# A change to a kernel

A Trainium2 kernel in raw Bass. Each change is traced through the code before it is run; then its result is given, and at the end why.

## The inputs

The reference program's inputs, by name, type and shape:

~~~text
L0_attn_x: float32 [8, 256, 256]
L0_attn_Wq: float32 [256, 256]
L0_attn_bq: float32 [256]
L0_attn_Wk: float32 [64, 256]
L0_attn_bk: float32 [64]
L0_attn_Wv: float32 [64, 256]
L0_attn_bv: float32 [64]
L0_attn_Wo: float32 [256, 256]
L0_attn_bo: float32 [256]
L0_attn_q_gain: float32 [16]
L0_ffn_router_w: float32 [8, 256]
L0_ffn_gate_w: float32 [8, 512, 256]
L0_ffn_up_w: float32 [8, 512, 256]
L0_ffn_down_w: float32 [8, 256, 512]
~~~

## The kernel

This version passes the check below. Parts that the changes do not touch are left out, as marked.

~~~python
from contextlib import ExitStack
import concourse.bass as bass
from concourse import mybir
F32, F16, BF16 = mybir.dt.float32, mybir.dt.float16, mybir.dt.bfloat16
I32 = mybir.dt.int32
ALU, ACT, AX = mybir.AluOpType, mybir.ActivationFunctionType, mybir.AxisListType
P = 128
B, S, D = 8, 256, 256
H, KVH = 16, 4
HD = D // H
E, I = 8, 512
TOP_P = 0.9
LN_EPS = 1e-5
RMS_EPS = 1.1920929e-07
NT = B * S // P
BT = 4
BLK = BT * P
KD = D // P
KI = I // P
QKVW = D + 2 * KVH * HD
QK = H + KVH
G = H // KVH
W3 = KD * I
VW = 3 * HD + 1
XS = 1024.0
WTOP = 14
TANH_C = 0.5 * 2.0 ** -WTOP / XS
H_C = 2.0 ** (-3 - 1 - 2 * WTOP - 20)
CF_C = 0.5 * 2.0 ** (3 - WTOP)
MASKED = -64.0
RANGES = {"fp": (0, 31), "wp": (3, 7), "ff": (4, 35), "ap": (8, 23), "qk": (9, 24), "a3": (10, 25), "hd": (12, 27),
          "pw": (13, 28), "os": (14, 29), "op": (15, 30), "st": (24, 35)}
CUTS = sorted({n for a, b in RANGES.values() for n in (a, b + 1) if n >= 4} | {5, 7})
RUNS = list(zip(CUTS, CUTS[1:]))
def active(n):
    return {f for f, (a, b) in RANGES.items() if a <= n <= b}
class Lane:
    def __init__(self, sem, stage, labels, extra=0):
        self.sem, self.labels = sem, labels
        self.first = RANGES[stage][0]
        self.per = len(labels)
        self.credit = self.per + extra
    def inc(self, instr, label):
        assert label in self.labels
        instr.then_inc(self.sem, 1)
    def value(self, n, label):
        return self.per * (n - self.first + 1) + self.labels.index(label) + 1
    def wait(self, eng, n, label):
        eng.wait_ge(self.sem, self.value(n, label))
BANK_USES = [
# ... lines 51 to 64 left out
USE = {"qk": 0, "op.tp": 1, "pw": 2, "sc0": 3, "fp.tp": 4, "pt0": 6, "a3": 7, "op.mm": 8, "pv0": 9, "sc1": 10,
       "fp.lg": 11, "pt1": 12}
def build(nc, d):
    with ExitStack() as ctx:
        def sb(name, shape, dt):
            return ctx.enter_context(nc.sbuf_tensor(name, shape, dt))
        def sem(name):
            return ctx.enter_context(nc.semaphore(name))
        X = sb("X", [P, NT, D], F32)
        W = sb("W", [P, E, 2, 3, W3], F16)
        room = sb("room", [P, 3 * W3], F32)
        stage = room[:, :].rearrange("p (j w) -> p j w", j=3)
        NP3 = 3 * G * P
        P32 = room[:, 0:NP3].rearrange("p (b g k) -> p b g k", b=3, g=G)
        PH, PL = (room[:, NP3 + j * NP3 // 2:NP3 + (j + 1) * NP3 // 2].bitcast(F16).rearrange(
            "p (b g k) -> p b g k", b=3, g=G) for j in range(2))
        XS16 = sb("XS16", [P, 2, 2, KD, BT, P], F16)
        HS = sb("HS", [P, 2, 2, KI, BLK], F16)
        TS = sb("TS", [P, 2, BLK], F32)
        H32 = sb("H32", [P, 2, BLK], F32)
        WT = sb("WT", [P, NT // BT, BT, E], F32)
        WTC = sb("WTC", [P, 2, BT], F32)
        MXW = sb("MXW", [P, 3], F32)
        MAW = sb("MAW", [P, 3], F32)
        PEW = sb("PEW", [P, 3], F32)
        SCW = sb("SCW", [P, 3], F32)
        GUD = sb("GUD", [P, 1], F32)
        TSC = sb("TSC", [P, E, 1], F32)
        CF = sb("CF", [P, E, 1], F32)
        RW = sb("RW", [P, KD, E], F32)
        WQKV = sb("WQKV", [P, KD, QKVW], F32)
        WO = sb("WO", [P, KD, D], F32)
        BQKV = sb("BQKV", [P, QKVW], F32)
        BO = sb("BO", [P, D], F32)
        GN = sb("GN", [P, H], F32)
        AG = sb("AG", [P, KVH, G], F32)
        SGN = sb("SGN", [P, H], F32)
        COS = sb("COS", [P, 2, HD // 2], F32)
        SIN = sb("SIN", [P, 2, HD // 2], F32)
        NSIN = sb("NSIN", [P, 2, HD // 2], F32)
        ident = sb("ident", [P, P], F32)
        ident16 = sb("ident16", [P, P], F16)
        MB = sb("MB", [P, G, P], F16)
        LOW = sb("LOW", [P, E, E], F32)
        MH = sb("MH", [P, QK], F32)
        LN = {k: (sb(f"ST{k}", [P, 6], F32), sb(f"MV{k}", [P, 2], F32), sb(f"VE{k}", [P, 1], F32),
                  sb(f"RS{k}", [P, 1], F32), sb(f"XN{k}", [P, D], F32), sb(f"XT{k}", [P, KD, P], F32))
              for k in ("f", "a")}
        NM = sb("NM", [P, 1], F32)
        EX = sb("EX", [P, E], F32)
        ES = sb("ES", [P, 1], F32)
        EC = sb("EC", [P, 1], F32)
        PR = sb("PR", [P, E], F32)
        EQ = sb("EQ", [P, E, E], F32)
        GT = sb("GT", [P, E, E], F32)
        CUM = sb("CUM", [P, E], F32)
        QKV = sb("QKV", [P, QKVW], F32)
        SQ = sb("SQ", [P, QK * HD], F32)
        SS = sb("SS", [P, QK], F32)
        MS = sb("MS", [P, QK], F32)
        RR = sb("RR", [P, QK], F32)
        QN = sb("QN", [P, QK * HD], F32)
        RA = sb("RA", [P, QK * HD], F32)
        RB = sb("RB", [P, QK, 2, HD // 2], F32)
        QS = sb("QS", [P, H, 4, HD], F16)
        KS = sb("KS", [P, KVH, 2, 4, HD], F16)
        VR = sb("VR", [P, 2, KVH, HD], F32)
        VS = sb("VS", [P, 3, 2, KVH, VW], BF16)
        QT = sb("QT", [P, 2, 2, H // 2, P], F16)
        KT = sb("KT", [P, 2, KVH, 2, 2, P], F16)
        MX = sb("MX", [P, 2, G], F32)
        NB = sb("NB", [P, 2, G], F32)
        RC = sb("RC", [P, 2 * G], F32)
        RD = sb("RD", [P, 2 * G, HD], F32)
        OB = sb("OB", [P, 2, 2, KVH, G * HD], F32)
        OS = sb("OS", [P, D], F32)
        OT = sb("OT", [P, KD, P], F32)
        GB = [ctx.enter_context(nc.psum_tensor(f"G{i}", [P, BLK], F32)) for i in range(2)]
        UB = [ctx.enter_context(nc.psum_tensor(f"U{i}", [P, BLK], F32)) for i in range(2)]
        YB = ctx.enter_context(nc.psum_tensor("YB", [P, BLK], F32))
        BA, BB, BC = (ctx.enter_context(nc.psum_tensor(f"B{c}", [P, BLK], F32)) for c in "ABC")
# ... lines 146 to 152 left out
        items = range(2)
        L = {}
        for name, stage_, labels in [
# ... lines 156 to 160 left out
            ("p_pw", "pw", ["pv"]), ("p_op", "op", ["tp", "mm"]),
            ("a_ff", "ff", [f"{s}{i}" for i in range(8) for s in ("tanh", "hi")]),
            ("a_xt", "fp", ["xt"]), ("a_rt", "fp", ["ex"]),
            ("a_wp", "wp", [f"hi{x}.{j}" for x in items for j in range(3)]),
            ("a_ap", "ap", ["xt"]), ("a_a3", "a3", ["qhi", "khi0", "khi1", "qe"]),
            ("a_hd", "hd", [f"{s}{x}.{i}" for x in items for s, c in (("e", 8), ("h", 3)) for i in range(c)]),
            ("a_op", "op", ["ot"]),
            ("v_ff", "ff", [f"{s}{i}" for i in range(8) for s in ("t", "h")]),
            ("v_y", "ff", [f"y{i}" for i in range(8)]), ("v_wc", "ff", ["wc0", "wc1"]),
            ("v_ln", "fp", ["stats", "aggr", "eps", "xn"]), ("v_sp", "fp", ["xh", "xl"]),
            ("v_rt", "fp", ["mx", "rc", "p", "eq", "gt", "cum", "wt"]),
            ("v_wp", "wp", [f"{s}{x}" for x in items for s in ("mx.0.", "mx.1.", "mx.2.", "cl", "pe", "rc", "sc", "tsc", "gu", "cf", "lo.0.", "lo.1.", "lo.2.")]),
            ("v_al", "ap", ["stats", "aggr", "eps", "xn"]),
            ("v_qk", "qk", ["qb", "ss", "ms"]),
            ("v_a3", "a3", ["qn", "rb0", "rb1", "r", "qlo", "klo0", "klo1", "ke0", "ke1"]),
            ("v_hd", "hd", ["mx0.0", "mx0.1", "nb0.0", "mx0.2", "nb0.1", "l0.0", "l0.1", "l0.2", "rc0", "rd0", "ob0",
                            "mx1.0", "mx1.1", "nb1.0", "mx1.2", "nb1.1", "l1.0", "l1.1", "l1.2"]),
            ("v_pw", "pw", ["rc", "rd", "ob"]), ("v_op", "op", ["ad"]),
            ("g_ff", "ff", [f"lo{i}" for i in range(8)]),
            ("g_ln", "fp", ["rs"]), ("g_rt", "fp", ["eq", "b", "bp"]), ("g_wp", "wp", ["ar0", "ar1"]),
            ("g_al", "ap", ["rs", "bo"]), ("g_qk", "qk", ["sq", "rr", "sg", "v1", "r1", "v2", "r2", "v3"]), ("g_a3", "a3", ["ra"]),
            ("g_os", "os", ["os"]),
            ("g_hd", "hd", ["k0.0", "k0.1", "k1.0", "k1.1"]),
        ]:
            extra = {"p_y": 4, "v_y": 4, "a_wp": 3, "v_wp": 13, "g_wp": 1}.get(name, 0)
            L[name] = Lane(sem(name), stage_, labels, extra)
        def give_credit(eng, prefix):
            for name, lane in L.items():
                if name.startswith(prefix):
                    eng.sem_inc(lane.sem, lane.credit)
        def wait_apart(lane, eng, n, label):
            lane.wait(eng, n, label)
            if not isinstance(n, int):
                eng.sem_inc(s_apart, 1)
        def steps(eng, body):
            for a, b in RUNS:
                if b - a == 1:
                    body(a, active(a))
                else:
                    with eng.Fori(a, b) as n:
                        body(n, active(a))
        def blk(n):
            return ((n - 4) // BT) % (NT // BT)
        def xpar(n):
            return (n // BT + 1) % 2
        def bank_ready(eng, n, act, use, banks="ABC"):
# ... lines 207 to 210 left out
            for bank in banks:
# ... lines 212 to 223 left out
                if found is not None:
                    (lane, label), m = found
                    L[lane].wait(eng, m, label)
        def pe_gu(eng, n, act, i):
            h, m = divmod(i, 4)
            e = (n % 4) * 2 + h
            if i == 0:
                L["v_sp"].wait(eng, n - 1 if "fp" in act else 31, "xl")
            if i % 4 == 0 and "wp" in act:
                L["a_wp"].wait(eng, n if h else n - 1, f"hi{1 - h}.2")
                L["v_wp"].wait(eng, n if h else n - 1, f"lo.2.{1 - h}")
            if i < 2:
                L["v_ff"].wait(eng, n - 1, f"h{i + 6}")
            else:
                L["v_ff"].wait(eng, n, f"h{i - 2}")
# ... lines 239 to 247 left out
        def pe_y(eng, n, i):
# ... lines 249 to 253 left out
            elif i == 4:
                L["a_ff"].wait(eng, n, "hi3")
            L["v_y"].wait(eng, n - 1 if i == 0 else n, f"y{(i - 1) % 8}")
            if isinstance(n, int) and n == 4:
                L["a_rt"].wait(eng, 3, "ex")
# ... lines 259 to 268 left out
            L["p_y"].inc(mm, f"y{i}")
        def pe_tp(eng, lane, ready, n, k_, bank, c):
            L[ready].wait(eng, n, "xn")
            for k in range(KD):
                mm = eng.transpose(bank[:, c + k * P:c + (k + 1) * P], LN[k_][4][:, k * P:(k + 1) * P], ident[:, :])
            L[lane].inc(mm, "tp")
        def pe_lg(eng, n, bank):
            L["a_xt"].wait(eng, n, "xt")
            for k in range(KD):
                mm = eng.matmul(bank[:, 0:E], LN["f"][5][:, k, :], RW[:, k, :], start=(k == 0), stop=(k == KD - 1))
            L["p_lg"].inc(mm, "lg")
        def pe_qkv(eng, n, act):
            bank_ready(eng, n, act, "qk")
            L["a_ap"].wait(eng, n - 1, "xt")
            for k in range(KD):
                mm = eng.matmul(BA[:, 0:QKVW], LN["a"][5][:, k, :], WQKV[:, k, :], start=(k == 0), stop=(k == KD - 1))
            L["p_qk"].inc(mm, "qkv")
# ... lines 286 to 318 left out
        def pe_pt(eng, n, act, it):
            for b, bank in enumerate((BA, BB, BC)):
                if b == 0:
                    L["g_hd"].wait(eng, n, f"k{it}.0")
                elif b == 1:
                    L["a_hd"].wait(eng, n, f"e{it}.7")
                else:
                    L["g_hd"].wait(eng, n, f"k{it}.1")
                bank_ready(eng, n, act, f"pt{it}", "ABC"[b])
                for g in range(G):
                    mm = eng.transpose(bank[:, g * P:(g + 1) * P], P32[:, b, g, :], ident[:, :])
                L["p_hd"].inc(mm, f"pt{it}.{b}")
# ... lines 331 to 345 left out
        def pe_op_tp(eng, n, act):
            bank_ready(eng, n, act, "op.tp")
            L["g_os"].wait(eng, n - 1, "os")
            for k in range(KD):
                mm = eng.transpose(BB[:, k * P:(k + 1) * P], OS[:, k * P:(k + 1) * P], ident[:, :])
            L["p_op"].inc(mm, "tp")
        def pe_op_mm(eng, n, act):
            if "a3" not in act:
                bank_ready(eng, n, act, "op.mm")
            L["a_op"].wait(eng, n, "ot")
            for k in range(KD):
                mm = eng.matmul(BB[:, D:2 * D], OT[:, k, :], WO[:, k, :], start=(k == 0), stop=(k == KD - 1))
            L["p_op"].inc(mm, "mm")
# ... lines 359 to 393 left out
        def act_tanh(eng, n, i):
            e = (n % 4) * 2 + i // 4
            L["p_gu"].wait(eng, n, f"gu{i}")
            wait_apart(L["v_ff"], eng, n - 1 if i < 2 else n, f"h{(i - 2) % 8}")
            L["a_ff"].inc(eng.activation(TS[:, i % 2, :], GB[i % 2][:, :], ACT.Tanh, scale=TSC[:, e, :]), f"tanh{i}")
        def act_hi(eng, n, i):
            h, m = divmod(i, 4)
            L["v_ff"].wait(eng, n, f"h{i}")
            if m == 0:
                L["p_y"].wait(eng, n if h else n - 1, "y3" if h else "y7")
            L["a_ff"].inc(eng.activation(HS[:, h, 0, m, :], H32[:, i % 2, :], ACT.Copy), f"hi{i}")
        def act_xt(eng, n, bank=None, both=False):
            L["p_fp"].wait(eng, n, "tp")
            if both:
                L["p_ap"].wait(eng, n, "tp")
            L["v_sp"].wait(eng, n - 1, "xl")
            L["p_lg"].wait(eng, n - 1, "lg")
            L["a_xt"].inc(eng.activation(LN["f"][5][:, :, :].rearrange("p a b -> p (a b)"),
                                         (BA if bank is None else bank)[:, 0:D], ACT.Copy), "xt")
        def act_rt(eng, n, bank):
            L["p_lg"].wait(eng, n, "lg")
            L["v_rt"].wait(eng, n, "mx")
            L["a_rt"].inc(eng.activation(EX[:, :], bank[:, 0:E], ACT.Exp, bias=NM[:, 0:1], accum_out=ES[:, 0:1]), "ex")
        def act_wp(eng, n, x, js):
            e = 2 * (n - 4) + 1 + x
            wait_apart(L["v_wp"], eng, n, f"sc{x}")
            for j in js:
                L["a_wp"].inc(eng.activation(W[:, e, 0, j, :], stage[:, j, :], ACT.Copy, scale=SCW[:, j:j + 1]), f"hi{x}.{j}")
        def act_exps(eng, n, it, qt, heads):
            kv = 2 * (n % 2) + it
            L["v_hd"].wait(eng, n, f"nb{it}.{qt}")
            wait_apart(L["p_hd"], eng, n if it else n - 1, "pt0.2" if it else "pt1.2")
            for g in heads:
                if qt == 0:
                    s, p = BA[:, g * P:(g + 1) * P], P32[:, 0, g, :]
                else:
                    s = (BB, BC)[g // 2][:, (g % 2) * 2 * P:(g % 2 + 1) * 2 * P].rearrange("p (a b) -> p a b", a=2)
                    p = P32[:, 1:3, g, :]
                L["a_hd"].inc(eng.activation(p, s, ACT.Exp, bias=NB[:, qt, g:g + 1], scale=AG[:, kv, g:g + 1]),
                              f"e{it}.{qt * G + g}")
        def act_ph(eng, n, it):
            L["p_hd" if it else "p_pw"].wait(eng, n, "pv0" if it else "pv")
            for b, bank in enumerate((BA, BB, BC)):
                L["p_hd"].wait(eng, n, f"pt{it}.{b}")
                L["a_hd"].inc(eng.activation(PH[:, b, :, :].rearrange("p a b -> p (a b)"), bank[:, :], ACT.Copy), f"h{it}.{b}")
        def act_ap_xt(eng, n):
            L["p_ap"].wait(eng, n, "tp")
            L["p_qk"].wait(eng, n, "qkv") if not isinstance(n, int) or n > 8 else None
            L["a_ap"].inc(eng.activation(LN["a"][5][:, :, :].rearrange("p a b -> p (a b)"), BA[:, D:2 * D], ACT.Copy), "xt")
        def act_a3_hi(eng, n):
            L["v_a3"].wait(eng, n, "r")
            L["p_a3"].wait(eng, n - 1, "kt")
            q = RA[:, 0:H * HD].rearrange("p (h c) -> p h c", c=HD)
            k = RA[:, H * HD:].rearrange("p (h c) -> p h c", c=HD)
            L["a_a3"].inc(eng.activation(QS[:, :, 0:4:2, :], q.unsqueeze(2).broadcast_to([P, H, 2, HD]), ACT.Copy), "qhi")
            for s in range(2):
                L["a_a3"].inc(eng.activation(KS[:, :, :, s, :], k.unsqueeze(2).broadcast_to([P, KVH, 2, HD]), ACT.Copy), f"khi{s}")
        def act_qe(eng, n):
            wait_apart(L["p_a3"], eng, n, "qt")
            L["a_a3"].inc(eng.activation(QT[:, ((n - 10) // 2) % 2, n % 2, :, :].rearrange("p a b -> p (a b)"),
                                         BA[:, :].bitcast(F16), ACT.Copy), "qe")
        def act_ot(eng, n):
            L["p_op"].wait(eng, n, "tp")
            L["p_op"].wait(eng, n - 1, "mm")
            L["a_op"].inc(eng.activation(OT[:, :, :].rearrange("p a b -> p (a b)"), BB[:, 0:D], ACT.Copy), "ot")
        def act_body(eng, n, act):
            first = isinstance(n, int) and n == 4
            last = isinstance(n, int) and n == 7
            for p in range(16):
# ... lines 463 to 473 left out
                if p == 2 and "a3" in act:
                    act_a3_hi(eng, n)
                if p in (4, 12) and "wp" in act and not (last and p == 12):
                    act_wp(eng, n, p // 8, (0, 1))
                if p in (4, 12) and "hd" in act:
                    act_exps(eng, n, p // 8, 1, (0, 1))
                if p == 5 and "fp" in act:
                    act_xt(eng, n, both="ap" in act)
                if p == 5 and "ap" in act:
                    act_ap_xt(eng, n)
                if p in (5, 13) and "wp" in act and not (last and p == 13):
                    act_wp(eng, n, p // 8, (2,))
                if p in (7, 15) and "hd" in act:
                    act_ph(eng, n, p // 8)
                if p == 9 and "a3" in act:
# ... lines 489 to 493 left out
        def dve_t(eng, n, i):
            L["a_ff"].wait(eng, n, f"tanh{i}")
            L["v_ff"].inc(eng.scalar_tensor_tensor(TS[:, i % 2, :], TS[:, i % 2, :], 1.0, GB[i % 2][:, :],
                                                   ALU.add, ALU.mult), f"t{i}")
        def dve_h(eng, n, i):
            L["v_ff"].wait(eng, n, f"t{i}")
            m, j = (n, i - 2) if i >= 2 else (n - 1, i + 6)
            L["a_ff"].wait(eng, m, f"hi{j}")
            L["g_ff"].wait(eng, m, f"lo{j}")
            L["v_ff"].inc(eng.scalar_tensor_tensor(H32[:, i % 2, :], TS[:, i % 2, :], H_C, UB[i % 2][:, :],
                                                   ALU.mult, ALU.mult), f"h{i}")
        def dve_wc(eng, n, act, h):
            e = (n % 4) * 2 + h
            if h == 0:
                L["v_rt"].wait(eng, n - 1 if "fp" in act else 31, "wt")
            L["v_y"].wait(eng, n if h else n - 1, "y3" if h else "y7")
            L["v_wc"].inc(eng.tensor_tensor(WTC[:, h, :], WT[:, blk(n), :, e], CF[:, e, :].broadcast_to([P, BT]),
                                            ALU.mult), f"wc{h}")
        def dve_y(eng, n, i):
            h, m = divmod(i, 4)
            L["p_y"].wait(eng, n, f"y{i}")
            L["v_y"].wait(eng, n - 1 if h == 0 else n, f"y{(i + 4) % 8}")
            L["v_wc"].wait(eng, n - 1 if h == 0 else n, f"wc{1 - h}")
            b = blk(n) if h else blk(n - 1)
            x = X[:, b * BT + m, :]
            L["v_y"].inc(eng.scalar_tensor_tensor(x, YB[:, 0:D], WTC[:, 1 - h, m:m + 1], x, ALU.mult, ALU.add), f"y{i}")
        def dve_ln(eng, n, lane, k, t):
            ST, MV, VE, _, _, _ = LN[k]
            L[lane].inc(eng.bn_stats(ST[:, :], X[:, t, :]), "stats")
            wait_apart(L[lane], eng, n, "stats")
            L[lane].inc(eng.bn_aggr(MV[:, :], ST[:, :]), "aggr")
            L[lane].wait(eng, n, "aggr")
            L[lane].inc(eng.tensor_scalar(VE[:, :], MV[:, 1:2], LN_EPS, None, ALU.add), "eps")
        def dve_xn(eng, n, lane, glane, k, t, free):
            _, MV, _, RS, XN, _ = LN[k]
            L[glane].wait(eng, n, "rs")
            L[free].wait(eng, n - 1, "tp")
            L[lane].inc(eng.tensor_scalar(XN[:, :], X[:, t, :], MV[:, 0:1], RS[:, 0:1], ALU.subtract, ALU.mult), "xn")
        def dve_split(eng, n):
            XT = LN["f"][5]
            par, c = (n // BT) % 2, n % BT
            L["a_xt"].wait(eng, n, "xt")
            L["p_gu"].wait(eng, n - 1, "gu7") if not (isinstance(n, int) and n < 5) else None
            L["v_sp"].inc(eng.tensor_scalar(XS16[:, par, 0, :, c, :], XT[:, :, :], XS, None, ALU.mult), "xh")
            L["v_sp"].wait(eng, n, "xh")
            L["v_sp"].inc(eng.scalar_tensor_tensor(XS16[:, par, 1, :, c, :], XT[:, :, :], XS, XS16[:, par, 0, :, c, :],
                                                   ALU.mult, ALU.subtract), "xl")
        def dve_rt1(eng, n, bank):
            L["p_lg"].wait(eng, n, "lg")
            L["v_rt"].inc(eng.tensor_reduce(NM[:, :], bank[:, 0:E], AX.X, ALU.max, negate=True), "mx")
        def dve_rt2(eng, n):
            L["a_rt"].wait(eng, n, "ex")
            L["v_rt"].inc(eng.reciprocal(EC[:, :], ES[:, :]), "rc")
            L["v_rt"].wait(eng, n, "rc")
            L["v_rt"].inc(eng.tensor_scalar(PR[:, :], EX[:, :], EC[:, 0:1], None, ALU.mult), "p")
            L["v_rt"].wait(eng, n, "p")
            pf = PR[:, :].unsqueeze(1).broadcast_to([P, E, E])
            pe = PR[:, :].unsqueeze(2).broadcast_to([P, E, E])
            L["v_rt"].inc(eng.tensor_tensor(EQ[:, :, :], pf, pe, ALU.is_equal), "eq")
            L["v_rt"].inc(eng.tensor_tensor(GT[:, :, :], pf, pe, ALU.is_gt), "gt")
        def dve_rt3(eng, n):
            L["g_rt"].wait(eng, n, "bp")
            L["v_rt"].inc(eng.tensor_reduce(CUM[:, :], EQ[:, :, :], AX.X, ALU.add), "cum")
            L["v_rt"].wait(eng, n, "cum")
            L["v_rt"].inc(eng.scalar_tensor_tensor(WT[:, (n // BT) % (NT // BT), n % BT, :], CUM[:, :], TOP_P, PR[:, :],
                                                   ALU.is_le, ALU.mult), "wt")
        def dve_mx(eng, n, x, js):
            e = 2 * (n - 4) + 1 + x
            for j in js:
                eng.wait_ge(s_w[j], 16 * (e + 1))
                L["v_wp"].inc(eng.tensor_reduce(MXW[:, j:j + 1], stage[:, j, :], AX.X, ALU.max,
                                                apply_absolute_value=True), f"mx.{j}.{x}")
        def dve_scale(eng, n, x):
            e = 2 * (n - 4) + 1 + x
            L["g_wp"].wait(eng, n, f"ar{x}")
            L["v_wp"].inc(eng.tensor_scalar(MAW[:, :], MAW[:, :], 1e-30, None, ALU.max), f"cl{x}")
            L["v_wp"].wait(eng, n, f"cl{x}")
            L["v_wp"].inc(eng.tensor_scalar(PEW[:, :].bitcast(I32), MAW[:, :].bitcast(I32), 0x7F800000, None,
                                            ALU.bitwise_and), f"pe{x}")
            L["v_wp"].wait(eng, n, f"pe{x}")
            L["v_wp"].inc(eng.reciprocal(SCW[:, :], PEW[:, :]), f"rc{x}")
            L["v_wp"].wait(eng, n, f"rc{x}")
            L["v_wp"].inc(eng.tensor_scalar(SCW[:, :], SCW[:, :], 2.0 ** WTOP, None, ALU.mult), f"sc{x}")
            L["v_wp"].inc(eng.tensor_scalar(TSC[:, e, :], PEW[:, 0:1], TANH_C, None, ALU.mult), f"tsc{x}")
            L["v_wp"].inc(eng.tensor_tensor(GUD[:, :], PEW[:, 0:1], PEW[:, 1:2], ALU.mult), f"gu{x}")
            L["v_wp"].wait(eng, n, f"gu{x}")
            L["v_wp"].inc(eng.tensor_scalar(CF[:, e, :], GUD[:, :], PEW[:, 2:3], CF_C, ALU.mult, ALU.mult), f"cf{x}")
        def dve_wlo(eng, n, x, js):
            e = 2 * (n - 4) + 1 + x
            for j in js:
                L["a_wp"].wait(eng, n, f"hi{x}.{j}")
                L["v_wp"].inc(eng.scalar_tensor_tensor(W[:, e, 1, j, :], stage[:, j, :], SCW[:, j:j + 1], W[:, e, 0, j, :],
                                                       ALU.mult, ALU.subtract), f"lo.{j}.{x}")
        def dve_qb(eng, n):
            L["p_qk"].wait(eng, n, "qkv")
            L["g_qk"].wait(eng, n - 1, "v3")
            L["v_qk"].inc(eng.tensor_tensor(QKV[:, :], BA[:, 0:QKVW], BQKV[:, :], ALU.add), "qb")
        def dve_ss(eng, n):
            L["g_qk"].wait(eng, n, "sq")
            L["v_qk"].inc(eng.tensor_reduce(SS[:, :], SQ[:, :].rearrange("p (h c) -> p h c", c=HD), AX.X, ALU.add), "ss")
            L["v_qk"].wait(eng, n, "ss")
            L["v_qk"].inc(eng.tensor_scalar(MS[:, :], SS[:, :], 1.0 / HD, RMS_EPS, ALU.mult, ALU.add), "ms")
        def dve_qn(eng, n):
            L["g_qk"].wait(eng, n - 1, "sg")
            L["v_a3"].inc(eng.tensor_tensor(QN[:, :].rearrange("p (h c) -> p h c", c=HD),
                                            QKV[:, 0:QK * HD].rearrange("p (h c) -> p h c", c=HD),
                                            RR[:, :].unsqueeze(2).broadcast_to([P, QK, HD]), ALU.mult), "qn")
        def dve_rb(eng, n, a):
            L["v_a3"].wait(eng, n, "qn")
            q4 = QN[:, :].rearrange("p (h a c) -> p h a c", a=2, c=HD // 2)
            table = (SIN, NSIN)[a]
            L["v_a3"].inc(eng.tensor_tensor(RB[:, :, a, :], q4[:, :, 1 - a, :],
                                            table[:, n % 2, :].unsqueeze(1).broadcast_to([P, QK, HD // 2]), ALU.mult), f"rb{a}")
        def dve_r(eng, n):
            L["v_a3"].wait(eng, n, "rb1")
            L["g_a3"].wait(eng, n, "ra")
            L["v_a3"].inc(eng.tensor_tensor(RA[:, :], RA[:, :], RB[:, :, :, :].rearrange("p h a c -> p (h a c)"), ALU.add), "r")
        def dve_a3_lo(eng, n):
            q = RA[:, 0:H * HD].rearrange("p (h c) -> p h c", c=HD)
            k = RA[:, H * HD:].rearrange("p (h c) -> p h c", c=HD)
            L["a_a3"].wait(eng, n, "qhi")
            L["v_a3"].inc(eng.tensor_tensor(QS[:, :, 1:4:2, :], q.unsqueeze(2).broadcast_to([P, H, 2, HD]),
                                            QS[:, :, 0:4:2, :], ALU.subtract), "qlo")
            L["a_a3"].wait(eng, n, "khi1")
            for s in range(2):
                L["v_a3"].inc(eng.tensor_tensor(KS[:, :, :, 2 + s, :], k.unsqueeze(2).broadcast_to([P, KVH, 2, HD]),
                                                KS[:, :, :, s, :], ALU.subtract), f"klo{s}")
        def dve_ke(eng, n, act):
            L["p_a3"].wait(eng, n, "kt")
            if "op" in act:
                L["p_op"].wait(eng, n, "mm")
            b16 = BB[:, :].bitcast(F16)[:, 0:KVH * P].rearrange("p (a b) -> p a b", a=KVH)
            par, t = ((n - 10) // 2) % 2, n % 2
            for h in range(2):
                lo, hi = h * P // 2, (h + 1) * P // 2
                L["v_a3"].inc(eng.tensor_copy(KT[lo:hi, par, :, h, t, :], b16[lo:hi, :, :]), f"ke{h}")
        def dve_max(eng, n, it):
            kv = 2 * (n % 2) + it
            def top(j):
                x = (BA[:, :].rearrange("p (g k) -> p g k", g=G) if j == 0 else
                     (BB, BC)[j - 1][:, :].rearrange("p (g k) -> p g k", g=2))
                out = MX[:, 0, :] if j == 0 else MX[:, 1, 2 * j - 2:2 * j]
                L["v_hd"].inc(eng.tensor_reduce(out, x, AX.X, ALU.max), f"mx{it}.{j}")
            def bias(qt, label):
                L["v_hd"].wait(eng, n, label)
                L["a_hd"].wait(eng, n if it else n - 1, f"e{1 - it}.{7 if qt else 3}")
                L["v_hd"].inc(eng.scalar_tensor_tensor(NB[:, qt, :], MX[:, qt, :], -1.0, AG[:, kv, :], ALU.mult, ALU.mult),
                              f"nb{it}.{qt}")
            L["p_hd"].wait(eng, n, f"sa{it}")
            top(0)
            L["p_hd"].wait(eng, n, f"sb{it}")
            top(1)
            bias(0, f"mx{it}.0")
            top(2)
            bias(1, f"mx{it}.2")
        def dve_pl(eng, n, it, bs):
            for b in bs:
                L["a_hd"].wait(eng, n, f"h{it}.{b}")
                L["v_hd"].inc(eng.tensor_tensor(PL[:, b, :, :].rearrange("p a b -> p (a b)"), (BA, BB, BC)[b][:, :],
                                                PH[:, b, :, :].rearrange("p a b -> p (a b)"), ALU.subtract), f"l{it}.{b}")
        def dve_sum(eng, n, lane, sfx, plane, plabel):
            o = BC[:, 0:2 * G * VW].rearrange("p (g c) -> p g c", c=VW)
            L[plane].wait(eng, n, plabel)
            L[lane].inc(eng.reciprocal(RC[:, :], o[:, :, VW - 1]), f"rc{sfx}")
            L[lane].inc(eng.tensor_reduce(RD[:, :, :], o[:, :, 0:3 * HD].rearrange("p g (s c) -> p g c s", s=3), AX.X, ALU.add),
                        f"rd{sfx}")
        def dve_ob(eng, n, lane, sfx, m, kv):
            L[lane].wait(eng, n, f"rd{sfx}")
            L[lane].inc(eng.tensor_tensor(OB[:, ((m - 12) // 2) % 2, :, kv, :].rearrange("p t (g c) -> p t g c", c=HD),
                                          RD[:, :, :].rearrange("p (t g) c -> p t g c", t=2),
                                          RC[:, :].rearrange("p (t g) -> p t g", t=2).unsqueeze(3).broadcast_to([P, 2, G, HD]),
                                          ALU.mult), f"ob{sfx}")
        def dve_op(eng, n):
            L["p_op"].wait(eng, n, "mm")
            L["g_al"].wait(eng, n - 7, "bo")
            x = X[:, n - 15, :]
            L["v_op"].inc(eng.tensor_tensor(x, BB[:, D:2 * D], x, ALU.add), "ad")
        def dve_fp_ready(eng, n, act):
            if isinstance(n, int) and n < 5:
                eng.wait_ge(s_x0 if n < 4 else s_x1, 16 if n < 4 else 16 * (NT // BT - 1))
            if not isinstance(n, int) and "op" in act or isinstance(n, int) and n > 15:
                L["v_op"].wait(eng, n - 1, "ad")
        def dve_body(eng, n, act):
            first = isinstance(n, int) and n == 4
            last = isinstance(n, int) and n == 7
            for p in range(16):
# ... lines 680 to 692 left out
                    dve_sum(eng, n, "v_pw", "", "p_pw", "pv")
                if p == 2 and "a3" in act:
                    dve_r(eng, n)
                if p in (3, 11) and "hd" in act:
                    dve_max(eng, n, p // 8)
                if p == 3 and not first or p == 11:
                    dve_y(eng, n, i)
                if p == 3 and "ap" in act:
                    dve_xn(eng, n, "v_al", "g_al", "a", n - 8, "p_ap")
                if p == 5 and "a3" in act:
# ... lines 703 to 717 left out
                if p == 14 and "fp" in act:
                    dve_rt1(eng, n, BA)
                    dve_rt2(eng, n)
                if "wp" in act and not (last and p > 8):
                    if p in (1, 9):
                        dve_mx(eng, n, p // 8, (0, 1))
                    if p in (3, 11):
                        dve_mx(eng, n, p // 8, (2,))
                        dve_scale(eng, n, p // 8)
                    if p in (5, 13):
                        dve_wlo(eng, n, p // 8, (0, 1))
                    if p in (7, 15):
                        dve_wlo(eng, n, p // 8, (2,))
                if first and p < 8 and p % 2 == 0:
                    dve_rt1(eng, i, (BA, BB, BC, YB)[i])
                if first and p < 8 and p % 2 == 1:
                    dve_rt2(eng, i)
                    dve_rt3(eng, i)
                if p % 2 == 0:
                    if i > 0 and i not in (2, 6) and not (first and i < 5):
                        dve_y(eng, n, i - 1)
                    if p == 2 and "ap" in act:
                        L["v_y"].wait(eng, n, "y0")
                        dve_ln(eng, n, "v_al", "a", n - 8)
                    dve_t(eng, n, i)
# ... lines 743 to 754 left out
        def pool_lo(eng, n, i):
            h, m = divmod(i, 4)
            L["a_ff"].wait(eng, n, f"hi{i}")
            L["g_ff"].inc(eng.tensor_tensor(HS[:, h, 1, m, :], H32[:, i % 2, :], HS[:, h, 0, m, :], ALU.subtract), f"lo{i}")
        def pool_rs(eng, n, vlane, glane, k):
            _, _, VE, RS, _, _ = LN[k]
            L[vlane].wait(eng, n, "eps")
            L[glane].inc(eng.tensor_tensor(RS[:, :], VE[:, :], MH[:, 0:1], ALU.pow), "rs")
        def pool_rank(eng, n):
            L["v_rt"].wait(eng, n, "gt")
            L["g_rt"].inc(eng.tensor_tensor(EQ[:, :, :], EQ[:, :, :], LOW[:, :, :], ALU.mult), "eq")
            L["g_rt"].wait(eng, n, "eq")
            L["g_rt"].inc(eng.tensor_tensor(EQ[:, :, :], EQ[:, :, :], GT[:, :, :], ALU.add), "b")
            L["g_rt"].wait(eng, n, "b")
            L["g_rt"].inc(eng.tensor_tensor(EQ[:, :, :], EQ[:, :, :], PR[:, :].unsqueeze(1).broadcast_to([P, E, E]), ALU.mult), "bp")
        def pool_wp(eng, n, x):
            wait_apart(L["v_wp"], eng, n, f"mx.2.{x}")
            L["g_wp"].inc(eng.partition_all_reduce(MAW[:, :], MXW[:, :], P, bass.bass_isa.ReduceOp.max), f"ar{x}")
        def pool_bo(eng, n):
            wait_apart(L["v_al"], eng, n, "xn")
            x = X[:, n - 8, :]
            L["g_al"].inc(eng.tensor_tensor(x, x, BO[:, :], ALU.add), "bo")
        def pool_sq(eng, n):
            L["v_qk"].wait(eng, n, "qb")
            L["g_qk"].inc(eng.tensor_tensor(SQ[:, :], QKV[:, 0:QK * HD], QKV[:, 0:QK * HD], ALU.mult), "sq")
        def pool_rr(eng, n):
            L["v_qk"].wait(eng, n, "ms")
            L["g_qk"].inc(eng.tensor_tensor(RR[:, :], MS[:, :], MH[:, :], ALU.pow), "rr")
            L["g_qk"].wait(eng, n, "rr")
            L["g_qk"].inc(eng.tensor_tensor(RR[:, 0:H], RR[:, 0:H], SGN[:, :], ALU.mult), "sg")
        def pool_ra(eng, n):
            L["v_a3"].wait(eng, n, "qn")
            L["v_a3"].wait(eng, n - 1, "klo1")
            L["a_a3"].wait(eng, n - 1, "khi1")
            c8 = HD // 2
            L["g_a3"].inc(eng.tensor_tensor(RA[:, :].rearrange("p (h c) -> p h c", c=c8), QN[:, :].rearrange("p (h c) -> p h c", c=c8),
                                            COS[:, n % 2, :].unsqueeze(1).broadcast_to([P, 2 * QK, c8]), ALU.mult), "ra")
        def pool_v(eng, n):
            v = QKV[:, QK * HD:].rearrange("p (h c) -> p h c", c=HD)
            vs = VS[:, ((n - 9) // 2) % 3, (n + 1) % 2, :, :]
            L["g_qk"].inc(eng.tensor_copy(vs[:, :, 0:HD], v), "v1")
            wait_apart(L["g_qk"], eng, n, "v1")
            L["g_qk"].inc(eng.tensor_tensor(VR[:, 0, :, :], v, vs[:, :, 0:HD], ALU.subtract), "r1")
            L["g_qk"].wait(eng, n, "r1")
            L["g_qk"].inc(eng.tensor_copy(vs[:, :, HD:2 * HD], VR[:, 0, :, :]), "v2")
            wait_apart(L["g_qk"], eng, n, "v2")
            L["g_qk"].inc(eng.tensor_tensor(VR[:, 1, :, :], VR[:, 0, :, :], vs[:, :, HD:2 * HD], ALU.subtract), "r2")
            L["g_qk"].wait(eng, n, "r2")
            L["g_qk"].inc(eng.tensor_copy(vs[:, :, 2 * HD:3 * HD], VR[:, 1, :, :]), "v3")
        def pool_mask(eng, n, it, j):
            b, e = ((0, 3), (2, 7))[j]
            wait_apart(L["a_hd"], eng, n, f"e{it}.{e}")
            L["g_hd"].inc(eng.affine_select(out=P32[:, b, :, :], in_=P32[:, b, :, :], compare_op=ALU.is_ge, fill=0.0,
                                            base=0, pattern=[[0, G], [-1, P]], channel_multiplier=1), f"k{it}.{j}")
        def pool_os(eng, n, act):
            L["v_pw"].wait(eng, n if "pw" in act else 28, "ob")
            if "op" in act:
                L["p_op"].wait(eng, n, "tp")
            L["g_os"].inc(eng.tensor_copy(OS[:, :], OB[:, ((n - 14) // 2) % 2, n % 2, :, :].rearrange("p a b -> p (a b)")), "os")
        def pool_body(eng, n, act):
            first = isinstance(n, int) and n == 4
            last = isinstance(n, int) and n == 7
            for p in range(16):
                i = p // 2
                if p == 0 and "fp" in act:
                    pool_rs(eng, n, "v_ln", "g_ln", "f")
                if p == 1 and "a3" in act:
                    pool_ra(eng, n)
                if p in (3, 11) and "wp" in act and not (last and p == 11):
                    pool_wp(eng, n, p // 8)
                if p == 2 and "ap" in act:
                    pool_rs(eng, n, "v_al", "g_al", "a")
                if p == 4 and "os" in act:
# ... lines 828 to 848 left out
        def _(eng):
            xt = d["x"].rearrange("(n p) d -> p n d", p=P)
            eng.dma_start(X[:, 0:BT, :], xt[:, 0:BT, :]).then_inc(s_x0, 16)
            def load_expert(e):
                for j, w in enumerate(("gate", "up", "down")):
                    eng.dma_start(stage[:, j, :], d[w][e]).then_inc(s_w[j], 16)
            load_expert(0)
            for b in range(1, NT // BT):
                eng.dma_start(X[:, b * BT:(b + 1) * BT, :], xt[:, b * BT:(b + 1) * BT, :]).then_inc(s_x1, 16)
            for e in range(1, E):
                n, x = (e - 1) // 2 + 4 - e % 2, e % 2
                for j, w in enumerate(("gate", "up", "down")):
                    L["v_wp"].wait(eng, n, f"lo.{j}.{x}")
                    eng.dma_start(stage[:, j, :], d[w][e]).then_inc(s_w[j], 16)
            def store(n, t):
                L["v_y"].wait(eng, n, "y3")
                eng.dma_start(d["out"][t, :, :], X[:, t, :]).then_inc(s_st, 16)
            for a, b in RUNS:
# ... lines 867 to 872 left out
            for t in range(NT - BT, NT):
                L["v_y"].wait(eng, 36, "y3")
                eng.dma_start(d["out"][t, :, :], X[:, t, :]).then_inc(s_st, 16)
            eng.wait_ge(s_st, 16 * NT)
        @block.gpsimd
        def _(eng):
# ... lines 879 to 892 left out
                pool_rs(eng, n, "v_ln", "g_ln", "f")
                if n == 1:
                    pool_wp(eng, 3, 1)
            eng.affine_select(out=MB[:, :, :], in_=MB[:, :, :], compare_op=ALU.is_ge, fill=MASKED, base=0,
                              pattern=[[0, G], [-1, P]], channel_multiplier=1).then_inc(s_i2, 1)
            eng.memset(KT[:, :, :, :, :, :], 0.0).then_inc(s_i2, 1)
            eng.memset(VS[:, :, :, :, :], 1.0).then_inc(s_i2, 1)
# ... lines 900 to 925 left out
        def _(eng):
            give_credit(eng, "v_")
            eng.wait_ge(s_i1, N_I1)
            for n in range(5):
# ... lines 930 to 933 left out
                    dve_scale(eng, 3, 1)
                if n > 0:
                    dve_split(eng, n - 1)
                if n == 3:
                    dve_wlo(eng, 3, 1, range(2))
                if n < 4:
                    dve_xn(eng, n, "v_ln", "g_ln", "f", n, "p_fp")
                if n == 1:
                    dve_mx(eng, 3, 1, range(3))
            dve_wlo(eng, 3, 1, (2,))
            eng.wait_ge(s_aw, 16 * 11)
            eng.tensor_scalar(SGN[:, :], GN[:, :], 0.0, 2.0, ALU.is_ge, ALU.mult).then_inc(s_ag, 1)
            eng.tensor_scalar(NSIN[:, :, :], SIN[:, :, :], -1.0, None, ALU.mult).then_inc(s_ag, 1)
            eng.wait_ge(s_ag, 1)
            eng.tensor_scalar(SGN[:, :], SGN[:, :], -1.0, None, ALU.add).then_inc(s_ag, 1)
            eng.wait_ge(s_ag, 3)
            eng.scalar_tensor_tensor(AG[:, :, :].rearrange("p a b -> p (a b)"), GN[:, :], float(HD) ** -0.5, SGN[:, :],
                                     ALU.mult, ALU.mult).then_inc(s_ag, 1)
            eng.wait_ge(s_ag, 4)
            steps(eng, lambda n, act: dve_body(eng, n, act))
# ... lines 954 to 956 left out
        def _(eng):
            give_credit(eng, "p_")
            eng.wait_ge(s_i1, N_I1)
            eng.wait_ge(s_rw, 16)
            for n in range(4):
                if n > 1:
                    L["a_xt"].wait(eng, n - 2, "xt")
                pe_tp(eng, "p_fp", "v_ln", n, "f", GB[n % 2], 0)
                pe_lg(eng, n, (BA, BB, BC, YB)[n])
            steps(eng, lambda n, act: pe_body(eng, n, act))
            for m in range(4):
                pe_y(eng, 36, m)
def kernel(**inputs):
# ... lines 970 to 972 left out
    def ktile(w):
        return np.ascontiguousarray(w.T.reshape(-1, P, w.shape[0]).transpose(1, 0, 2))
    def experts(w):
        return np.ascontiguousarray(np.stack([ktile(w[e]).reshape(P, -1) for e in range(E)]))
# ... lines 977 to 991 left out
    aps = {k: nc.dram_tensor(f"in_{k}", v.shape, mybir.dt.from_np(v.dtype), kind="ExternalInput").ap()
           for k, v in arrays.items()}
    aps["out"] = nc.dram_tensor("out_y", (NT, P, D), F32, kind="ExternalOutput").ap()
# ... lines 995 to 998 left out
~~~

## The check

Each version is built for the chip and then run in the instruction-level simulator with its race detector on. The run must end, and the outputs must be finite and agree with the reference within bounds. A version can fail by a data race, a semaphore race, a deadlock, NaN or inf, wrong values, a read of memory that it has not written, or a refusal by the build. The simulator fills memory that was never written with NaN and refuses most reads of bytes that still belong to an earlier tile.

## Change 1, to the kernel above

~~~diff
--- before.py
+++ after.py
@@ -169,7 +169,7 @@
             ("v_y", "ff", [f"y{i}" for i in range(8)]), ("v_wc", "ff", ["wc0", "wc1"]),
             ("v_ln", "fp", ["stats", "aggr", "eps", "xn"]), ("v_sp", "fp", ["xh", "xl"]),
             ("v_rt", "fp", ["mx", "rc", "p", "eq", "gt", "cum", "wt"]),
-            ("v_wp", "wp", [f"{s}{x}" for x in items for s in ("mx.0.", "mx.1.", "mx.2.", "cl", "pe", "rc", "sc", "tsc", "gu", "cf", "lo.0.", "lo.1.", "lo.2.")]),
+            ("v_wp", "wp", [f"{s}{x}" for x in items for s in ("mx.0.", "mx.1.", "mx.2.", "cl", "pe", "rc", "sc", "tsc", "gu", "cf", "lo.2.")]),
             ("v_al", "ap", ["stats", "aggr", "eps", "xn"]),
             ("v_qk", "qk", ["qb", "ss", "ms"]),
             ("v_a3", "a3", ["qn", "rb0", "rb1", "r", "qlo", "klo0", "klo1", "ke0", "ke1"]),
@@ -177,12 +177,12 @@
                             "mx1.0", "mx1.1", "nb1.0", "mx1.2", "nb1.1", "l1.0", "l1.1", "l1.2"]),
             ("v_pw", "pw", ["rc", "rd", "ob"]), ("v_op", "op", ["ad"]),
             ("g_ff", "ff", [f"lo{i}" for i in range(8)]),
-            ("g_ln", "fp", ["rs"]), ("g_rt", "fp", ["eq", "b", "bp"]), ("g_wp", "wp", ["ar0", "ar1"]),
+            ("g_ln", "fp", ["rs"]), ("g_rt", "fp", ["eq", "b", "bp"]), ("g_wp", "wp", [f"{s}{x}" for x in items for s in ("ar", "lo.0.", "lo.1.")]),
             ("g_al", "ap", ["rs", "bo"]), ("g_qk", "qk", ["sq", "rr", "sg", "v1", "r1", "v2", "r2", "v3"]), ("g_a3", "a3", ["ra"]),
             ("g_os", "os", ["os"]),
             ("g_hd", "hd", ["k0.0", "k0.1", "k1.0", "k1.1"]),
         ]:
-            extra = {"p_y": 4, "v_y": 4, "a_wp": 3, "v_wp": 13, "g_wp": 1}.get(name, 0)
+            extra = {"p_y": 4, "v_y": 4, "a_wp": 3, "v_wp": 11, "g_wp": 3}.get(name, 0)
             L[name] = Lane(sem(name), stage_, labels, extra)
         def give_credit(eng, prefix):
             for name, lane in L.items():
@@ -232,6 +232,7 @@
             if i % 4 == 0 and "wp" in act:
                 L["a_wp"].wait(eng, n if h else n - 1, f"hi{1 - h}.2")
                 L["v_wp"].wait(eng, n if h else n - 1, f"lo.2.{1 - h}")
+                L["g_wp"].wait(eng, n if h else n - 1, f"lo.1.{1 - h}")
             if i < 2:
                 L["v_ff"].wait(eng, n - 1, f"h{i + 6}")
             else:
@@ -474,7 +475,7 @@
                 if p == 2 and "a3" in act:
                     act_a3_hi(eng, n)
                 if p in (4, 12) and "wp" in act and not (last and p == 12):
-                    act_wp(eng, n, p // 8, (0, 1))
+                    act_wp(eng, n, p // 8, (0,))
                 if p in (4, 12) and "hd" in act:
                     act_exps(eng, n, p // 8, 1, (0, 1))
                 if p == 5 and "fp" in act:
@@ -482,7 +483,7 @@
                 if p == 5 and "ap" in act:
                     act_ap_xt(eng, n)
                 if p in (5, 13) and "wp" in act and not (last and p == 13):
-                    act_wp(eng, n, p // 8, (2,))
+                    act_wp(eng, n, p // 8, (1, 2))
                 if p in (7, 15) and "hd" in act:
                     act_ph(eng, n, p // 8)
                 if p == 9 and "a3" in act:
@@ -578,11 +579,12 @@
             L["v_wp"].inc(eng.tensor_tensor(GUD[:, :], PEW[:, 0:1], PEW[:, 1:2], ALU.mult), f"gu{x}")
             L["v_wp"].wait(eng, n, f"gu{x}")
             L["v_wp"].inc(eng.tensor_scalar(CF[:, e, :], GUD[:, :], PEW[:, 2:3], CF_C, ALU.mult, ALU.mult), f"cf{x}")
-        def dve_wlo(eng, n, x, js):
+        def w_lo(eng, n, x, js):
             e = 2 * (n - 4) + 1 + x
             for j in js:
                 L["a_wp"].wait(eng, n, f"hi{x}.{j}")
-                L["v_wp"].inc(eng.scalar_tensor_tensor(W[:, e, 1, j, :], stage[:, j, :], SCW[:, j:j + 1], W[:, e, 0, j, :],
+                lane = "g_wp" if j < 2 else "v_wp"
+                L[lane].inc(eng.scalar_tensor_tensor(W[:, e, 1, j, :], stage[:, j, :], SCW[:, j:j + 1], W[:, e, 0, j, :],
                                                        ALU.mult, ALU.subtract), f"lo.{j}.{x}")
         def dve_qb(eng, n):
             L["p_qk"].wait(eng, n, "qkv")
@@ -627,7 +629,7 @@
             for h in range(2):
                 lo, hi = h * P // 2, (h + 1) * P // 2
                 L["v_a3"].inc(eng.tensor_copy(KT[lo:hi, par, :, h, t, :], b16[lo:hi, :, :]), f"ke{h}")
-        def dve_max(eng, n, it):
+        def dve_max(eng, n, it, qt):
             kv = 2 * (n % 2) + it
             def top(j):
                 x = (BA[:, :].rearrange("p (g k) -> p g k", g=G) if j == 0 else
@@ -639,13 +641,15 @@
                 L["a_hd"].wait(eng, n if it else n - 1, f"e{1 - it}.{7 if qt else 3}")
                 L["v_hd"].inc(eng.scalar_tensor_tensor(NB[:, qt, :], MX[:, qt, :], -1.0, AG[:, kv, :], ALU.mult, ALU.mult),
                               f"nb{it}.{qt}")
-            L["p_hd"].wait(eng, n, f"sa{it}")
-            top(0)
-            L["p_hd"].wait(eng, n, f"sb{it}")
-            top(1)
-            bias(0, f"mx{it}.0")
-            top(2)
-            bias(1, f"mx{it}.2")
+            if qt == 0:
+                L["p_hd"].wait(eng, n, f"sa{it}")
+                top(0)
+                L["p_hd"].wait(eng, n, f"sb{it}")
+                top(1)
+                bias(0, f"mx{it}.0")
+            else:
+                top(2)
+                bias(1, f"mx{it}.2")
         def dve_pl(eng, n, it, bs):
             for b in bs:
                 L["a_hd"].wait(eng, n, f"h{it}.{b}")
@@ -693,10 +697,13 @@
                     dve_sum(eng, n, "v_pw", "", "p_pw", "pv")
                 if p == 2 and "a3" in act:
                     dve_r(eng, n)
-                if p in (3, 11) and "hd" in act:
-                    dve_max(eng, n, p // 8)
-                if p == 3 and not first or p == 11:
-                    dve_y(eng, n, i)
+                if p in (3, 11):
+                    if "hd" in act:
+                        dve_max(eng, n, p // 8, 0)
+                    if not (first and p == 3):
+                        dve_y(eng, n, i)
+                    if "hd" in act:
+                        dve_max(eng, n, p // 8, 1)
                 if p == 3 and "ap" in act:
                     dve_xn(eng, n, "v_al", "g_al", "a", n - 8, "p_ap")
                 if p == 5 and "a3" in act:
@@ -719,15 +726,12 @@
                     dve_rt1(eng, n, BA)
                     dve_rt2(eng, n)
                 if "wp" in act and not (last and p > 8):
-                    if p in (1, 9):
-                        dve_mx(eng, n, p // 8, (0, 1))
-                    if p in (3, 11):
-                        dve_mx(eng, n, p // 8, (2,))
+                    if p % 8 in (0, 1, 2):
+                        dve_mx(eng, n, p // 8, (p % 8,))
+                    if p % 8 == 4:
                         dve_scale(eng, n, p // 8)
-                    if p in (5, 13):
-                        dve_wlo(eng, n, p // 8, (0, 1))
-                    if p in (7, 15):
-                        dve_wlo(eng, n, p // 8, (2,))
+                    if p % 8 == 7:
+                        w_lo(eng, n, p // 8, (2,))
                 if first and p < 8 and p % 2 == 0:
                     dve_rt1(eng, i, (BA, BB, BC, YB)[i])
                 if first and p < 8 and p % 2 == 1:
@@ -820,8 +824,11 @@
                     pool_rs(eng, n, "v_ln", "g_ln", "f")
                 if p == 1 and "a3" in act:
                     pool_ra(eng, n)
-                if p in (3, 11) and "wp" in act and not (last and p == 11):
-                    pool_wp(eng, n, p // 8)
+                if "wp" in act and not (last and p > 8):
+                    if p % 8 == 3:
+                        pool_wp(eng, n, p // 8)
+                    if p % 8 in (5, 6):
+                        w_lo(eng, n, p // 8, (p % 8 - 5,))
                 if p == 2 and "ap" in act:
                     pool_rs(eng, n, "v_al", "g_al", "a")
                 if p == 4 and "os" in act:
@@ -858,7 +865,7 @@
             for e in range(1, E):
                 n, x = (e - 1) // 2 + 4 - e % 2, e % 2
                 for j, w in enumerate(("gate", "up", "down")):
-                    L["v_wp"].wait(eng, n, f"lo.{j}.{x}")
+                    L["g_wp" if j < 2 else "v_wp"].wait(eng, n, f"lo.{j}.{x}")
                     eng.dma_start(stage[:, j, :], d[w][e]).then_inc(s_w[j], 16)
             def store(n, t):
                 L["v_y"].wait(eng, n, "y3")
@@ -893,6 +900,7 @@
                 pool_rs(eng, n, "v_ln", "g_ln", "f")
                 if n == 1:
                     pool_wp(eng, 3, 1)
+            w_lo(eng, 3, 1, (0, 1))
             eng.affine_select(out=MB[:, :, :], in_=MB[:, :, :], compare_op=ALU.is_ge, fill=MASKED, base=0,
                               pattern=[[0, G], [-1, P]], channel_multiplier=1).then_inc(s_i2, 1)
             eng.memset(KT[:, :, :, :, :, :], 0.0).then_inc(s_i2, 1)
@@ -934,13 +942,11 @@
                     dve_scale(eng, 3, 1)
                 if n > 0:
                     dve_split(eng, n - 1)
-                if n == 3:
-                    dve_wlo(eng, 3, 1, range(2))
                 if n < 4:
                     dve_xn(eng, n, "v_ln", "g_ln", "f", n, "p_fp")
                 if n == 1:
                     dve_mx(eng, 3, 1, range(3))
-            dve_wlo(eng, 3, 1, (2,))
+            w_lo(eng, 3, 1, (2,))
             eng.wait_ge(s_aw, 16 * 11)
             eng.tensor_scalar(SGN[:, :], GN[:, :], 0.0, 2.0, ALU.is_ge, ALU.mult).then_inc(s_ag, 1)
             eng.tensor_scalar(NSIN[:, :, :], SIN[:, :, :], -1.0, None, ALU.mult).then_inc(s_ag, 1)
~~~

### Trace

1. Hunks in order.
- `v_wp` labels drop `lo.0.`, `lo.1.`: 11 per item, 22 per step.
- `g_wp` labels become `ar`, `lo.0.`, `lo.1.` per item: 6 per step. Extras become 11 and 3.
- `pe_gu` adds a wait on `g_wp` `lo.1`.
- `act_body` moves `hi{x}.1` from p 4/12 to p 5/13.
- `dve_wlo` becomes `w_lo`, with the lane picked by j. It touches `stage`, `SCW`, `W`.
- `dve_max` is split by `qt`, with `dve_y` between the halves. Banks BA, BB, BC, YB.
- DVE weight work moves: mx at p%8 = 0, 1, 2, scale at 4, lo.2 at 7.
- `pool_body` runs `w_lo` for j=0 at p%8=5 and j=1 at 6.
- The sync engine waits on `g_wp` for j<2.
- Pool and DVE prologues: Pool runs `w_lo(eng, 3, 1, (0, 1))`, DVE only `(2,)`.

2. Lane arithmetic. `value` is per*(n-first+1)+index+1, with first 3.
- `v_wp`: credit 22+11=33. `mx.0.1` at n=3 is 22+11+1=34, the first real increment. `lo.2.1` is 44, and `mx.0.0` at n=4 is 45.
- `g_wp`: credit 6+3=9. `ar1` at n=3 is 6+3+1=10, `lo.0.1` 11, `lo.1.1` 12, `ar0` at n=4 13.
- `a_wp` stays at credit 9 with `hi1.0` at 10.
The missing x=0 half of n=3 is covered exactly by the extras.

3. Does each engine increment in label order? DVE issues mx.0, mx.1, mx.2 at p 0, 1, 2, then cl to cf at 4, then lo.2 at 7; the list has the same order. Pool issues ar at 3, lo.0 at 5, lo.1 at 6, then ar1 at 11, lo.0.1 at 13, lo.1.1 at 14; also the same. In the prologue Pool issues `pool_wp(eng, 3, 1)` at n=1 and `w_lo` after the loop. DVE has mx at n=1, scale in a later trip, lo.2 at the end. At n=7 the guard `not (last and p > 8)` stops DVE and Pool alike, and ACT has its own `last` tests. Each lane has one engine apart from nothing else, so no foreign increment can meet a wait.

4. Can the DVE rewrite `SCW` while Pool still reads it for the previous expert? Earlier all three lo reads were on the DVE. For x=1 at n=4, `dve_scale` first executes `L["g_wp"].wait(eng, n, f"ar{x}")`, value 6*2+3+1=16. Reaching 16 needs `lo.0.0` (14) and `lo.1.0` (15) already counted, and those increments are attached to the reading instructions. The ACT reads end with `hi0.2`, which the DVE waited for in lo.2. The wait on `ar{x}` orders the overwrite.

5. Does Pool read finished `SCW`, `stage` and `W[..., 0, j]`? `w_lo` waits `a_wp` `hi{x}.{j}`. ACT issued that after waiting `sc{x}`, so both the scale and the hi half are complete. Expert e's DMA precedes via `s_w[j]` and the mx reduction. No dependence is missing.

6. Can the DMA overwrite `stage` slot j early? For e=1: n = 0+4-1 = 3, x=1, waiting `lo.0.1` and `lo.1.1` on `g_wp` and `lo.2.1` on `v_wp`. For e=2: n=4, x=0. For e=7: n=6, x=1. The lo is the last reader of each slot, with ACT's hi read before it and the mx read before that. mx.0 for e=1 waits `s_w[0]` at 32, the second load. Ordered for each j.

7. Does PE see both halves of W? At n=4, h=0 uses e=0 and waits n=3: `hi1.2`, `lo.2.1` (44), `g_wp` `lo.1.1` (12), which includes lo.0. At n=7, h=1 uses e=7 and waits `hi0.2`, `lo.2.0`, `lo.1.0`. That same wait puts Pool's last `stage` reads before n=7's matmuls. `P32` and `PH` reuse `room` from n=12, behind `nb` values that depend on PE scores issued after those waits. The alias is closed through PE.

8. `MXW`: next item's mx.0 is written at p 8, after `dve_scale` waited for `ar0`, whose instruction read `MXW`. `MAW`: the next `ar` waits `mx.2` of the next item, past every cl and pe of this one. Both hold.

9. Deadlock around one item in n=5. DVE p 0-2 mx; Pool p 3 waits mx.2; DVE p 4 scale waits ar; ACT p 4 waits sc and gives hi.0; Pool p 5 waits hi.0; ACT p 5 gives hi.1 and hi.2; Pool p 6 waits hi.1; DVE p 7 waits hi.2. Every edge goes to the same or an earlier slot. `dve_scale` stands before `dve_t` in the DVE source, so a tanh issued after the ACT copy cannot close a cycle. `act_xt` precedes hi.1 at ACT p 5, waiting `p_fp` tp, which rests on Pool's `rs` at p 0.

10. n=4 is tighter: scale at p 4 is now after `dve_rt3(eng, 1)` at p 3, which waits Pool's rank and ACT's exp of item 1. Their positions in `pool_body` and `act_body` are left out. The DVE slots for item 1 are p 2 and 3; matching slots elsewhere come before ACT p 4 and Pool p 5. The all-reduce at Pool p 3 itself waits only for mx.2 at DVE p 2, which needs item 0 alone. No printed line forms a cycle.

11. Prologue: Pool now waits for hi1.0 and hi1.1 of n=3 before the `s_i2` work. Those need the DVE scale, which needs `ar1` from Pool's n=1 trip, already issued. Previously the DVE waited for the same copies before `dve_xn` of n=3, so ACT can produce them without xn 3. Where `s_i2` is awaited is left out; the printed PE and DVE prologues do not wait on it before this point.

12. `dve_max` split: for it=0 the order mx0.0, mx0.1, nb0.0, mx0.2, nb0.1 is kept in `v_hd`. top(2) reads BC, covered by the `sb` wait issued earlier on the DVE. nb0.1 still waits `mx0.2`. `dve_y` waits `p_y` y1 (y5 at p 11); printed `pe_y` waits name `hi3` and `v_y`, not nb0.1, while the PE position of y1 relative to `pt0` is left out. `dve_y` keeps its condition, skipping only n=4, p=3. No lane order changes.

13. Is the new Pool operand set legal? All operands are SBUF: fp32 `stage`, a [P,1] `SCW` column, fp16 `W`, fp16 out; no PSUM, which Pool cannot touch. Both inputs span all partitions. The Trainium skill says ordinary elementwise Pool work computes in fp32, so the lo value is the same. It does not say whether `scalar_tensor_tensor` is accepted on this engine, and the kernel has no other Pool use. That remains the main doubt. The cross-core hazard of consecutive Pool instructions does not arise: after `partition_all_reduce`, `w_lo` reads nothing Pool wrote. The plain wait with a loop-valued `e` in run (5,7) has no `s_apart` increment; `pool_ra` likewise mixes plain waits with an indexed operand, yet the purpose of `wait_apart` is not printed, so a small doubt stays.

14. Weighing: lane counts, orders and reuse all close. The riskiest new access is Pool's read of `SCW` against the next reciprocal, closed by `L["g_wp"].wait(eng, n, f"ar{x}")`. The residual risk is a build refusal of the Pool instruction, then a cycle through unseen slots at n=4. The forecast is a pass.

Verdict before the run: it passes the check (chance of passing: 69 in 100).

### Result

The version was refused by the build.

~~~text
ValueError: I-212: Engine Pool is invalid for TensorScalarPtr instruction. Must be DVE. A scalar_tensor_tensor runs only on the Vector engine (DVE), and the compiler refuses the program. Use nc.vector.scalar_tensor_tensor
  line 1001, in kernel: build(nc, aps)
  line 884, in build: @block.gpsimd
  line 903, in _: w_lo(eng, 3, 1, (0, 1))
  line 587, in w_lo: L[lane].inc(eng.scalar_tensor_tensor(W[:, e, 1, j, :], stage[:, j, :], SCW[:, j:j + 1], W[:, e, 0, j, :],
~~~

## Trying a fix

Step 13 leaves this as its main doubt: I-212 refuses `scalar_tensor_tensor` on Pool, line 587, reached from line 903, the added Pool call. Both Pool passes, j=0 and j=1, share it. The repair needs two `tensor_tensor` instructions, a counted wait between them, and the `g_wp` extra raised to 5.

~~~diff
--- before.py
+++ after.py
@@ -178,10 +178,10 @@
             ("v_pw", "pw", ["rc", "rd", "ob"]), ("v_op", "op", ["ad"]),
             ("g_ff", "ff", [f"lo{i}" for i in range(8)]),
-            ("g_ln", "fp", ["rs"]), ("g_rt", "fp", ["eq", "b", "bp"]), ("g_wp", "wp", [f"{s}{x}" for x in items for s in ("ar", "lo.0.", "lo.1.")]),
+            ("g_ln", "fp", ["rs"]), ("g_rt", "fp", ["eq", "b", "bp"]), ("g_wp", "wp", [f"{s}{x}" for x in items for s in ("ar", "mu.0.", "lo.0.", "mu.1.", "lo.1.")]),
             ("g_al", "ap", ["rs", "bo"]), ("g_qk", "qk", ["sq", "rr", "sg", "v1", "r1", "v2", "r2", "v3"]), ("g_a3", "a3", ["ra"]),
             ("g_os", "os", ["os"]),
             ("g_hd", "hd", ["k0.0", "k0.1", "k1.0", "k1.1"]),
         ]:
-            extra = {"p_y": 4, "v_y": 4, "a_wp": 3, "v_wp": 11, "g_wp": 3}.get(name, 0)
+            extra = {"p_y": 4, "v_y": 4, "a_wp": 3, "v_wp": 11, "g_wp": 5}.get(name, 0)
             L[name] = Lane(sem(name), stage_, labels, extra)
         def give_credit(eng, prefix):
@@ -584,7 +584,13 @@
             for j in js:
                 L["a_wp"].wait(eng, n, f"hi{x}.{j}")
-                lane = "g_wp" if j < 2 else "v_wp"
-                L[lane].inc(eng.scalar_tensor_tensor(W[:, e, 1, j, :], stage[:, j, :], SCW[:, j:j + 1], W[:, e, 0, j, :],
-                                                       ALU.mult, ALU.subtract), f"lo.{j}.{x}")
+                if j < 2:
+                    L["g_wp"].inc(eng.tensor_tensor(stage[:, j, :], stage[:, j, :], SCW[:, j:j + 1].broadcast_to([P, W3]),
+                                                    ALU.mult), f"mu.{j}.{x}")
+                    wait_apart(L["g_wp"], eng, n, f"mu.{j}.{x}")
+                    L["g_wp"].inc(eng.tensor_tensor(W[:, e, 1, j, :], stage[:, j, :], W[:, e, 0, j, :], ALU.subtract),
+                                  f"lo.{j}.{x}")
+                else:
+                    L["v_wp"].inc(eng.scalar_tensor_tensor(W[:, e, 1, j, :], stage[:, j, :], SCW[:, j:j + 1], W[:, e, 0, j, :],
+                                                           ALU.mult, ALU.subtract), f"lo.{j}.{x}")
         def dve_qb(eng, n):
             L["p_qk"].wait(eng, n, "qkv")
~~~

Pool already runs `tensor_tensor` with broadcast and mixed-width operands. Scaling `stage` in place follows the `hi` and `mx` reads and precedes the DMA's `lo` wait. `SCW` is a power of two, so values stay the same. The lane counts 10 per step, credit 15, first `ar1` 16. Risks are a cycle through left-out slots, now that Pool waits for ACT, and the register-valued wait before the indexed subtraction. Neither has printed evidence against it, so a pass is likelier. Chance of passing: 76 in 100.

The patched version deadlocked.

~~~text
DeadlockException: Deadlock detected!
simulate(): machine quiescent with 53 timeline(s) still parked — deadlock:
  core 0 I-102: parked on SemWait { wait: SyncWait { sync_type: semaphore, id: 131, ant_name: Some("v_y"), wait_mode: sem_ge_imm, wait_value: Some(172), wait_reg: None }, receive_overhead_ns: 0 }
  core 0 I-1857: parked on SemWait { wait: SyncWait { sync_type: semaphore, id: 130, ant_name: Some("v_ff"), wait_mode: sem_ge_imm, wait_value: Some(74), wait_reg: None }, receive_overhead_ns: 4 }
  core 0 I-4371: parked on SemWait { wait: SyncWait { sync_type: semaphore, id: 104, ant_name: Some("s_w0"), wait_mode: sem_ge_imm, wait_value: Some(144), wait_reg: None }, receive_overhead_ns: 7 }
  core 0 I-4374: parked on DeviceAcquire { device: Engine { engine: DVE, component: WAIT_STAGE }, role: OTHER, parts: DeviceParts { mask: 65535, mode: 0 } }
[cut]
~~~

### A second try, on top of the first

The first cause holds: the Pool refusal is gone, and a second fault of change 1, hidden by it, shows. I-4371 waits for `s_w0` to reach 144. In `dve_mx`, 16 * (e + 1) = 144 gives e = 8, hence n = 7, x = 1. Eight experts exist, so the loads end at 128. The DVE guard `not (last and p > 8)` excluded the old slots 9, 11, 13 and 15, but the change moved mx.0 to `p % 8 == 0`, and p = 8 passes it. The DVE stops there. The wait for `v_ff` at 74 is h4 of n = 7, which the DVE issues later; `v_y` at 172 is y3 of n = 24. The list is cut. The repair must exclude p = 8 in the DVE body. Pool's guard needs nothing: its slots 11, 13 and 14 exceed 8.

~~~diff
--- before.py
+++ after.py
@@ -732,5 +732,5 @@
                     dve_rt1(eng, n, BA)
                     dve_rt2(eng, n)
-                if "wp" in act and not (last and p > 8):
+                if "wp" in act and not (last and p >= 8):
                     if p % 8 in (0, 1, 2):
                         dve_mx(eng, n, p // 8, (p % 8,))
~~~

The DVE then issues no reduction for an absent expert; Pool's and ACT's second halves at n = 7 were already skipped, and no printed wait asks for `mx.0.1` there. The simulator reached n = 7, so the new Pool pair completed its loop trips. What has not run is the split `dve_max` from n = 12, with `dve_y` between its halves. Its cycle risk rests on left-out PE and bank lines; the label order is intact, so a pass is likely. Chance of passing: 83 in 100.

The patched version passed the check.

The run confirms both repairs together in the simulator; the patched version was not run on a chip. The patch cures both faults and keeps both passes on Pool. Neither the separate multiply's rounding outside the normal range nor `wait_apart`, whose purpose is not printed, was tested alone. The first try's "needs two `tensor_tensor` instructions" is too strong: an ACT copy with `scale=SCW[:, j:j + 1]` could scale `stage`, leaving Pool one. The DVE parked at n=7, p=8 shows Pool's pairs done through n=6. It had waited for none of the `lo.0.0` and `lo.1.0` of n=7.

## Why change 1 failed

The deciding rule comes from the build's message: a `scalar_tensor_tensor` runs only on the DVE. The operands are all SBUF and are not what is refused. Before the change the line stood in `dve_wlo`, called in the printed lines only from DVE code, which protected it. Pool now issues `tensor_tensor`, a form that it already issued in `pool_lo`.

The second rule is that a wait for a load must have a load behind it. The old slots protected the DVE: at n=7 none of the second half's slots was 8, the one slot of that half that `p > 8` lets through.

On a chip. The build refuses this version, so no program exists and nothing reaches a chip.

The trace in hindsight. Step 13 found the place and left it as a doubt below a pass. Every printed `scalar_tensor_tensor` before the change is in a DVE function, while the printed elementwise Pool work uses `tensor_tensor` and `tensor_copy`. That was a warning to weigh heavily.

Step 3 is false where it says that the guard `not (last and p > 8)` "stops DVE and Pool alike". It stops Pool, whose first slot of the second half is 11, but not the DVE's new slot 8. The build's refusal hid this, and the first try's run showed it. The patched version has `p >= 8` in `dve_body`. Setting n=7 and p=8 in the guard, then e=8 in the wait of `dve_mx`, would have shown it by reading. The residual risks in step 14 leave this wait out for the same reason. Step 7 is too wide where it puts Pool's last `stage` reads before "n=7's matmuls": the wait stands at i=4, so it orders the matmuls of h=1 and later, which is enough for the reuse of `room` from n=12.

To carry over. When work moves to another engine, check each instruction form against that engine, and treat a form never issued there as a leading risk. When it moves to another slot, rerun the last-trip guard with the new slot number, here p=8 against `p > 8`.
